# A change to a kernel

A Trainium2 kernel in raw Bass. Each change is traced through the code before it is run; then its result is given, and at the end why.

## The inputs

From the reference program:

~~~python
kernel_name = 'mk_conv_attn_hybrid_d2_conv_nhwc768_r4_7c8586'
~~~

The reference program's inputs, by name, type and shape:

~~~text
x: float32 [16, 16, 16, 192]
L0_conv_W1: float32 [192, 192]
L0_conv_b1: float32 [192]
L1_attn_ln_w: float32 [192]
L1_attn_ln_b: float32 [192]
L1_attn_W_hidden: float32 [768, 192]
L1_attn_b_hidden: float32 [768]
L1_attn_W_qk: float32 [32, 192]
L1_attn_b_qk: float32 [32]
L1_attn_gamma: float32 [2, 32]
L1_attn_beta: float32 [2, 32]
L1_attn_W_out: float32 [192, 384]
L1_attn_b_out: float32 [192]
L1_ffn_Wr: float32 [8, 192]
L1_ffn_Wi: float32 [8, 768, 192]
L1_ffn_bi: float32 [8, 768]
L1_ffn_Wo: float32 [8, 192, 768]
L1_ffn_bo: float32 [8, 192]
~~~

## The kernel

This version passes the check below. Parts that the changes do not touch are left out, as marked.

~~~python
from contextlib import ExitStack
import numpy as np
import concourse.bass as bass
from concourse import mybir
IMAGES, SIDE, D = 16, 16, 192
TOKENS = IMAGES * SIDE * SIDE
SEQ = SIDE * SIDE
P = 128
HALVES = SEQ // P
GROUPS = 32
GC = D // GROUPS
BLOCK = 3
# ... lines 13 to 15 left out
KC = 96
NKC = D // KC
# ... lines 18 to 20 left out
EXPERTS, FF = 8, 768
FCHUNKS = FF // P
KA = P
KB = D - P
BIAS_HI, BIAS_LO = KB, 96
KBB = BIAS_LO + 1
# ... lines 27 to 30 left out
REGION = TOKENS + P
SPARE = EXPERTS * REGION
ID, WEIGHT, DATA = 0, 1, 2
ROW = DATA + D
WIDE = D + KB
ROWS_P = TOKENS // P
TWO = 2 * P
HALF_TILES = (2 * TOKENS + EXPERTS * (P - 1)) // P
PAIRS = (HALF_TILES - EXPERTS) // 2
SINGLES = HALF_TILES - 2 * PAIRS
MOE_TILES = PAIRS + SINGLES
assert TWO == SEQ and PAIRS % 2 == 1 and SINGLES >= EXPERTS
MAX_PAIRS = TOKENS // TWO
FIRST_TILES = 7
FIRST_IMAGES = IMAGES - 4
IMAGE_PAIRS = IMAGES // 2
assert FIRST_TILES % 2 == 1 and FIRST_TILES < PAIRS
assert 2 * FIRST_IMAGES * SEQ - EXPERTS * (TWO - 1) > FIRST_TILES * TWO
LN_EPS = 1e-5
SCALED = IMAGES - 4
X_GROUPS = (1, 1, 2, 4, 8)
assert sum(X_GROUPS) == IMAGES
_WIDTHS = [("ident", P), ("ones", P), ("before", P), ("fwd0", 2 * FCH), ("fwd1", 2 * FCH),
# ... lines 54 to 60 stand in the diff
    CONST_W += _w
def shape_constants():
    c = np.zeros((P, CONST_W), np.float32)
    def put(name, a):
        lo, _ = CONST_AT[name]
        c[:a.shape[0], lo:lo + a.shape[1]] = a
    k, n = np.arange(BLOCK)[:, None], np.arange(BLOCK)[None, :]
# ... lines 68 to 81 left out
    assert not fwd[:P, FCH + FCH // 2:].any() and not fwd[P:, :FCH].any()
    put("ident", np.eye(P))
    put("ones", np.ones((P, P)))
    put("before", np.triu(np.ones((P, P)), 1))
    put("fwd0", fwd[:P, :2 * FCH])
    put("fwd1", fwd[P:, FCH:])
    put("inv0a", inv[:FCH, :P])
    put("inv0b", inv[FCH:2 * FCH, :P])
    put("inv1b", inv[FCH:2 * FCH, P:])
    put("inv1c", inv[2 * FCH:, P:])
    assert not inv[:FCH, P:].any() and not inv[2 * FCH:, :P].any()
    every = np.ones((P, 1))
    put("expert_no", every * np.arange(EXPERTS)[None])
    put("list_base", every * (np.arange(EXPERTS) * REGION)[None])
    put("tile_rows", every * (np.arange(TOKENS // P) * P)[None])
    put("pair_rows", every * (np.arange(MAX_PAIRS) * TWO)[None])
# ... lines 98 to 104 stand in the diff
def wait(eng, sem, value):
    if isinstance(value, int) and value <= 0:
        return
    eng.wait_ge(sem, value)
# ... lines 109 to 113 left out
        self.eng, self.sem, self.count, self.extra = eng, sem, 0, 0
# ... lines 115 to 117 left out
    def wait(self):
        self.eng.wait_ge(self.sem, self.count + self.extra)
    def link(self, ins):
        self.mark(ins)
        self.wait()
def pipeline(eng, step, first, last, ahead, behind, unroll=1, parity=False, chain=None, per=0, upto=None, skip=0):
    assert not parity or unroll == 2
    def run(i, odd):
        step(i, odd) if parity else step(i)
    n = last + 1 - behind
    lo, hi = behind + 1 + skip, (n if upto is None else upto) - ahead
    hi -= (hi - lo) % unroll
    for i in range(first, lo):
        run(i, i % 2)
    with eng.Fori(lo, hi - unroll + 1, unroll) as i:
        if chain:
            start = chain.count
            chain.extra = (i - lo) * per
        for u in range(unroll):
            run(i + u if u else i, (lo + u) % 2)
    if chain:
        assert chain.count - start == per * unroll, (chain.count - start, per)
        chain.count = start + per * (hi - lo)
        chain.extra = 0
    for i in range(hi, last + 1):
        run(i, i % 2)
def build(nc, x, consts, w1, b1, ln_w, ln_b, w_hid, w_qk, b_hid, b_qk, b_i, gamma, beta, w_out, w_out_t, b_out, b_col, w_r,
          w_i, w_o, b_o, out):
    f32, f32r, i32, bf16 = mybir.dt.float32, mybir.dt.float32r, mybir.dt.int32, mybir.dt.bfloat16
    ALU, ACT, AX = mybir.AluOpType, mybir.ActivationFunctionType, mybir.AxisListType
    ds = bass.ds
    lists = nc.dram_tensor("lists", (SPARE + TWO, ROW), f32, kind="Internal").ap()
    ctx = ExitStack()
    with ctx:
        def sb(name, shape, dt=f32):
            return ctx.enter_context(nc.sbuf_tensor(name, shape, dt))
        def sem(name):
            return ctx.enter_context(nc.semaphore(name))
        const = sb("const", [P, CONST_W])
        def K(name, rows=P):
            lo, hi = CONST_AT[name]
            return const[0:rows, lo:hi]
        w_o_sb = sb("w_o_sb", [P, EXPERTS, FCHUNKS, D])
        X = sb("X", [P, IMAGES * HALVES, D])
        moments = sb("moments", [P, IMAGES * HALVES, 2])
        slot_width = DATA + WIDE
        conv_only = sb("conv_only", [P, max(NKC * D + NFC * D, 4 * slot_width)])
        w1_sb = conv_only[0:KC + 1, 0:NKC * D].rearrange("p (k c) -> p k c", c=D)
        gsum = sb("gsum", [P, 2 * GROUPS])
        gsq = sb("gsq", [P, 2 * GROUPS])
        gmean = sb("gmean", [P, 2 * GROUPS])
        gvar = sb("gvar", [P, 2 * GROUPS])
# ... lines 170 to 178 stand in the diff
        table_first = sb("table_first", [P, GC])
        conv_stats = sb("conv_stats", [P, 2 * HALVES, 6])
        mom = sb("mom", [P, HALVES, 2])
# ... lines 182 to 187 left out
        a_scale = sb("a_scale", [P, IMAGES * HALVES])
        ln_sb = sb("ln_sb", [P, 2, 2])
        gb_sb = sb("gb_sb", [QK3, 6])
        b_out_sb = sb("b_out_sb", [P, D])
        w_r_sb = sb("w_r_sb", [KC, NKC, EXPERTS])
        rs1 = sb("rs1", [P, IMAGES * HALVES])
        ln_var = sb("ln_var", [P, IMAGES * HALVES])
        ln_neg = sb("ln_neg", [P, IMAGES * HALVES])
        ln_work = sb("ln_work", [P, IMAGES * HALVES])
        n_scale = sb("n_scale", [P, IMAGES * HALVES])
        n_bias = sb("n_bias", [P, IMAGES * HALVES])
# ... lines 199 to 211 left out
        xc_more = in_hT[:, 0:2 * HALVES * D].rearrange("p (a t c) -> p a t c", a=2, t=HALVES)
        xsq_more = in_hT[:, 2 * HALVES * D:3 * HALVES * D].rearrange("p (t c) -> p t c", t=HALVES)
        def squared(n):
            return xsq_more if n % 2 else xsq[:, :, :]
# ... lines 216 to 218 left out
        gateT, gatedT = (in_hT[:, at * HID // P * SEQ:(at + 1) * HID // P * SEQ].rearrange("p (k n) -> p k n", n=SEQ)
                         for at in (1, 2))
        simT = in_hT[:, 3 * HID // P * SEQ:3 * HID // P * SEQ + HALVES * SEQ].rearrange("p (t n) -> p t n", n=SEQ)
        assert HALVES * HID <= HID // P * SEQ
# ... lines 223 to 227 left out
        u_pow = sb("u_pow", [P, HALVES])
        minus_half = sb("minus_half", [P, HALVES])
        next_ids = sb("next_ids", [P, HALVES], i32)
# ... lines 231 to 238 stand in the diff
        sorted_logits = sb("sorted_logits", [P, HALVES, EXPERTS])
        sorted_experts = sb("sorted_experts", [P, HALVES, EXPERTS], mybir.dt.uint32)
        chosen = sb("chosen", [P, 2, HALVES * EXPERTS])
        in_row = sb("in_row", [P, EXPERTS], bf16)
        in_first = sb("in_first", [P, EXPERTS])
        picked = sb("picked", [P, 2, HALVES * EXPERTS])
        diff = sb("diff", [P, HALVES])
# ... lines 246 to 252 stand in the diff
        n_tiles = sb("n_tiles", [P, EXPERTS])
        t_end = sb("t_end", [P, EXPERTS])
        t_start = sb("t_start", [P, EXPERTS])
# ... lines 256 to 262 left out
        tile_expert = sb("tile_expert", [1, MOE_TILES], i32)
        tile_row = sb("tile_row", [1, MOE_TILES], i32)
        list_end = sb("list_end", [P, EXPERTS], i32)
        w_hi = sb("w_hi", [P, 2, SLICE], f32r)
        w_lo = sb("w_lo", [P, 2, SLICE], f32r)
        we_all = sb("we_all", [P, EXPERTS, 2 * FF])
        we_hi = sb("we_hi", [P, 2, 2 * FF], f32r)
        we_lo = sb("we_lo", [P, 2, 2 * FF], f32r)
# ... lines 271 to 273 left out
        def late_buffer(width, rows=P):
            at = late_at[0]
# ... lines 276 to 289 left out
        later_parts = (nA_hi, nA_lo, nB)
# ... lines 291 to 296 left out
        gate = sb("gate", [1, 3], i32)
        ps = ctx.enter_context(nc.psum_tensor("ps", [P, 8, 512], f32))
        ps_coef = ps[0:KC, 0:2, 0:NFC * FCH]
        ps_mix = ps[:, 2:4, :].rearrange("p b (k c) -> p (b k) c", c=256)[0:FCH, 0:NFC, 0:D]
        ps_conv = ps[:, 4, 0:HALVES * D].rearrange("p (t c) -> p t c", c=D)
        ps_gsum, ps_gsq = ps[:, 5, 0:2 * GROUPS], ps[:, 6, 0:2 * GROUPS]
        REACH = FCH + FCH // 2
        ps_nT = ps[:, 0, :].rearrange("p (k n) -> p k n", k=2)
        ps_z = ps[0:QK3, 1, 0:SEQ]
        ps_sim = ps[:, 1, :].rearrange("p (t n) -> p t n", t=HALVES)
        ps_v = ps[:, 2:4, 0:HID]
        ps_vr = ps[:, 2:4, 0:VR]
        ps_av = ps[:, 2:4, :].rearrange("p b (k n) -> p (b k) n", n=SEQ)[:, 0:HID // P, :]
        ps_gate = ps[:, 4:6, :].rearrange("p b (k n) -> p (b k) n", n=SEQ)[:, 0:HID // P, :]
        ps_out = ps[:, 6, 0:HALVES * OUT_W].rearrange("p (t c) -> p t c", c=OUT_W)
        ps_rows_before = ps[:, 7, 384:384 + EXPERTS]
        ps_rows_all = ps[:, 7, 448:448 + EXPERTS]
        ps_table = [ps[0:1, 7, 0:2 * P], ps[0:1, 4, 0:2 * P], ps[0:1, 5, 0:2 * P]]
        prep_at = np.cumsum([0, HID, QK, 2 * EXPERTS, HID // P * EXPERTS]).tolist()
# ... lines 316 to 321 stand in the diff
            return ps[:, bank, :].rearrange("p (k n) -> p k n", k=2)
        ps_y = ps[:, 6:8, 0:2 * D].rearrange("p b (t c) -> p b t c", c=D)
        ld_const, ld_rest, ld_w1, ld_attn, ld_exp = (sem(f"ld_{n}") for n in ("const", "rest", "w1", "attn", "exp"))
# ... lines 325 to 328 left out
        gate_open = [sem(f"gate_open_{n}") for n in ("even", "odd")]
        we_hi_done, we_done = sem("we_hi_done"), sem("we_done")
# ... lines 331 to 339 left out
        coef_ps, coef_done = sem("coef_ps"), sem("coef_done")
# ... lines 341 to 350 left out
        weights_done, l1_done, out_read = sem("weights_done"), sem("l1_done"), sem("out_read")
        u_var_done, u_pow_done, u_done = sem("u_var_done"), sem("u_pow_done"), sem("u_done")
        row_a_done, row_b_done = sem("row_a_done"), sem("row_b_done")
        in_row_done, prefix_ps, prefix_read, diff_done, tanh_done, slots_done = (
            sem(n) for n in ("in_row_done", "prefix_ps", "prefix_read", "diff_done", "tanh_done",
                             "slots_done"))
        ids_a_done, ids_b_done, scattered = sem("ids_a_done"), sem("ids_b_done"), sem("scattered")
        sum_done = sem("sum_done")
        stored, padded, padded_late = sem("stored"), sem("padded"), sem("padded_late")
        tiles_done, pads_ready = sem("tiles_done"), sem("pads_ready")
        sT_hi_done = sem("sT_hi_done")
        bias_hi_done = sem("bias_hi_done")
        ends_done, table_in, table_ps = sem("ends_done"), sem("table_in"), sem("table_ps")
        rows_in = [sem(f"rows_in_{n}") for n in ("even", "odd")]
        twin_done = sem("twin_done")
# ... lines 366 to 371 stand in the diff
        ATTN = dict(first=-1, last=IMAGES, ahead=4, behind=1, unroll=2)
        MOE = dict(first=1, last=MOE_TILES, ahead=1, behind=1, unroll=2, parity=True, upto=PAIRS)
        def rows_of(j):
            return 1 if isinstance(j, int) and j >= PAIRS else 2
        def added_before(j):
            if isinstance(j, int):
                return 32 * min(j, PAIRS) + 16 * max(j - PAIRS, 0)
            return j * 32
        def row_parts(j):
            return second_parts if isinstance(j, int) and j == 1 else later_parts
        def last_image(i):
            return isinstance(i, int) and i == IMAGES - 1
        def absent(i, n=IMAGES):
            return isinstance(i, int) and not 0 <= i < n
# ... lines 386 to 403 left out
        def pad_lists(eng, experts, done):
            eng.wait_ge(ends_done, 1)
            for e in experts:
                at = eng.value_load(list_end[0:1, e:e + 1], min_val=e * REGION, max_val=e * REGION + TOKENS)
                eng.dma_start(lists[ds(at, P), :], pad_rows[:, :]).then_inc(done, 16)
        @block.sync
        def _(sp):
            split = CONST_AT["ones"][1]
            sp.dma_start(const[:, 0:split], consts[:, 0:split]).then_inc(ld_const, 16)
            first = 0
            for n, (group, images) in enumerate(zip(ld_x, X_GROUPS)):
                here = slice(first * HALVES, (first + images) * HALVES)
                sp.dma_start(X[:, here, :], x[:, here, :]).then_inc(group, 16)
# ... lines 417 to 419 left out
                if n == 2:
# ... lines 421 to 429 left out
                    sp.dma_start(w_out_sb[:, :, 0:D], w_out).then_inc(ld_prep, 16)
# ... lines 431 to 440 left out
            sp.dma_start(out[TOKENS:TOKENS + P, :], pad_rows[:, DATA:ROW]).then_inc(stored, 16)
            for n in range(2):
                sp.dma_start(lists[SPARE + n * P:SPARE + (n + 1) * P, :], pad_rows[:, :]).then_inc(padded, 16)
            ov = out[0:TOKENS, :].rearrange("(p n) c -> p n c", p=P)
            def store(i):
                wait_alone(sp, t2_done, i + 1, ld_const)
                sp.dma_start(ov[:, tiles(i), :], X[:, tiles(i), :]).then_inc(stored, 16)
# ... lines 448 to 450 left out
            with sp.Fori(0, IMAGES - 2) as i:
                store(i)
            def load_tile(j, odd):
                at = sp.value_load(tile_row[0:1, ds(j, 1)], min_val=0, max_val=SPARE)
                n = rows_of(j)
                sp.dma_start(slot_rows[:, odd, 0:n, 0:ROW],
                             lists[ds(at, n * P), :].rearrange("(p t) c -> p t c", t=n)).then_inc(rows_in[odd], 16)
            sp.wait_ge(tiles_done, 2)
            sp.wait_ge(scattered, 16 * 2 * HALVES * FIRST_IMAGES)
            for j in range(2):
                load_tile(j, j)
            store(IMAGES - 2)
            def load_next(j, odd):
                wait_alone(sp, sT_ps, j - 1, ld_const)
                sp.wait_ge(meta_done, j - 1)
                load_tile(j, odd)
            for j in range(2, FIRST_TILES):
                if j == 4:
                    store(IMAGES - 1)
                load_next(j, j % 2)
                if j == 4:
                    pad_lists(sp, range(EXPERTS // 2), padded)
            sp.wait_ge(tiles_done, 6)
            sp.wait_ge(padded, 16 * (EXPERTS // 2 + 2))
            sp.wait_ge(padded_late, 16 * (EXPERTS // 2))
            sp.wait_ge(scattered, 16 * 2 * HALVES * IMAGES)
            load_next(FIRST_TILES, FIRST_TILES % 2)
            with sp.Fori(FIRST_TILES + 1, PAIRS - 1, 2) as j:
                for odd in range(2):
                    load_next(j + odd, odd)
            for j in range(PAIRS - 1, MOE_TILES):
                load_next(j, j % 2)
        @block.gpsimd
        def _(pool):
            chain = Chain(pool, pool_self)
            last_rows = ((coef[KC:KC + 1, NKC - 1, :], 1.0),
                         (nB_bias[KB:KBB - 1, :].bitcast(f32), 0.0),
                         (nB_bias[BIAS_HI:BIAS_HI + 1, :].bitcast(f32), 1.0),
                         (nB_bias[BIAS_LO:BIAS_LO + 1, :].bitcast(f32), 1.0))
            for n, (dst, value) in enumerate(last_rows):
# ... lines 491 to 494 left out
            def widen():
                pool.wait_ge(ld_hid, 16 * 4)
                pool.wait_ge(ld_prep, 16 * 6)
                for row in (BIAS_HI, BIAS_LO):
                    pool.tensor_copy(ln_b_wide[:, :, row:row + 1], ln_sb[:, 1, :].unsqueeze(2))
                for k in range(NKC):
                    last = pool.tensor_scalar(b_wide[:, k, :], K("ones", KC), b_col_sb[:, k:k + 1], None, ALU.mult)
                last.then_inc(wide_done, 1)
            def set_up_lists():
# ... lines 504 to 515 stand in the diff
            def centre(n):
                wait(pool, sq_done, n - 3)
                wait(pool, xn_done, n - 3)
                wait_alone(pool, gmean_done, n // 2 + 1, ld_const)
                pool.tensor_tensor(grouped(centred(n)), grouped(X[:, of_image(n), :]),
                                   over_channels(pair_group(gmean, n % 2)), ALU.subtract).then_inc(xc_done, 1)
            def scale(n):
                wait(pool, coef_ps, n)
                wait_alone(pool, grs_done, n // 2 + 1, ld_const)
                pool.tensor_tensor(grouped(xn[:, :, :]), grouped(centred(n)),
                                   over_channels(pair_group(grs[:, n // 2 % 2, :], n % 2)), ALU.mult).then_inc(xn_done, 1)
            def conv_step(p):
# ... lines 528 to 538 left out
                if p == 0:
                    widen()
                if p == IMAGE_PAIRS - 1:
# ... lines 542 to 580 stand in the diff
                n = rows_of(j)
                wait(pool, gate_open[odd], nth - 1)
                pool.wait_ge(y_done[odd], nth)
# ... lines 584 to 586 left out
                for t in range(n):
                    pool.indirect_dma_start(
                        out=out, out_offset=bass.IndirectOffsetOnAxis(ap=y_row[:, odd, t:t + 1], axis=0),
                        in_=y_sb[:, odd, t, :], in_offset=None, compute_op=ALU.add).then_inc(added, 16)
            for j in range(2):
                add_rows(j, j, 1)
            with pool.Fori(2, PAIRS // 2 + 1) as nth:
                for odd in range(2):
                    add_rows((nth - 1) * 2 + odd, odd, nth)
            for j in range(PAIRS - 1, MOE_TILES):
                add_rows(j, j % 2, j // 2 + 1)
        @block.scalar
        def _(act):
# ... lines 600 to 603 left out
            def normalise(i):
                wait(act, nT_ps, i)
                act.wait_ge(scales_done, 1 if isinstance(i, int) and i <= 2 else 2)
                for t in range(HALVES):
                    at = ds(i * HALVES + t, 1)
# ... lines 609 to 612 left out
            def weight_high_parts(k):
# ... lines 614 to 618 left out
                act.activation(w_hi[:, k, HID:VR], hid_in[:, k, HID:VR], ACT.Copy).then_inc(hi_done, 1)
            def bias_high_parts():
# ... lines 621 to 626 left out
                act.activation(b_qk_hi[lo, :].bitcast(f32r), ps_b_qk[lo, :], ACT.Copy).then_inc(bias_hi_done, 1)
            def gate_bias_high():
# ... lines 629 to 631 left out
                act.activation(b_hi[lo, VR:SLICE].bitcast(f32r), ps_b_hid[lo, :], ACT.Copy).then_inc(bias_hi_done, 1)
# ... lines 633 to 639 left out
            def keep_coef(n):
                act.wait_ge(coef_ps, n + 1)
                act.activation(coef[0:KC, :, :], ps_coef, ACT.Copy).then_inc(coef_done, 1)
# ... lines 643 to 666 left out
            def base_of(i):
                wait_alone(act, normed_done, i + 1, ld_const)
                for t in range(HALVES):
                    at = ds(i * HALVES + t, 1)
# ... lines 671 to 685 left out
            def weights_high(j, odd):
# ... lines 687 to 689 left out
                wait(act, h_ps, (j - 1) * (FCHUNKS // 2))
                for k in range(2):
                    here = slice(k * FF, (k + 1) * FF)
                    act.activation(we_hi[:, odd, here].unsqueeze(1), we_all[:, ds(e, 1), here],
                                   ACT.Copy).then_inc(we_hi_done, 1)
            def rows_high(j):
                n = rows_of(j) * P
                hi, _, both = row_parts(j)
                act.wait_ge(sT_ps, j + 1)
                act.activation(hi[:, 0:n], ps_sT(j)[:, 0, 0:n], ACT.Copy)
                act.activation(both[:, 0:n], ps_sT(j)[:, 1, 0:n], ACT.Copy).then_inc(sT_hi_done, 1)
            def gelu(j, odd):
                n = rows_of(j) * P
                e = act.value_load(tile_expert[0:1, ds(j, 1)], min_val=0, max_val=EXPERTS - 1)
                for b in range(FCHUNKS // 2):
                    act.wait_ge(h_ps, j * (FCHUNKS // 2) + b + 1)
# ... lines 706 to 709 left out
                    last.then_inc(h_done, 1)
            def attn_step(i, odd):
# ... lines 712 to 726 left out
                if last_image(i):
                    rows_high(0)
                    rows_high(1)
                    weights_high(1, 1)
                if last_image(r):
# ... lines 732 to 734 left out
                    rows_high(2)
                if not absent(i + 1):
                    act.wait_ge(nT_ps, i + 2)
                    act.activation(nB_bias[0:KB, :], ps_nT[0:KB, 1, :], ACT.Copy).then_inc(nB_bias_done, 1)
                    act.activation(n_hi[:, :, :], ps_nT, ACT.Copy).then_inc(nT_hi_done, 1)
                if not absent(i + 1) and not (isinstance(i, int) and i < 0):
                    base_of(i + 1)
                if not absent(i + 2) and not (isinstance(i, int) and i < 0):
                    normalise(i + 2)
                if not absent(i + 1):
                    act.wait_ge(z_ps, i + 2)
                    act.activation(zT[:, :], ps_z, ACT.Silu).then_inc(z_done, 1)
                    query_key_high(i + 1)
# ... lines 748 to 773 stand in the diff
            act.wait_ge(stored, 16 * (IMAGES + 1))
        @block.vector
        def _(dve):
            chain = Chain(dve, dve_self)
            INV_GROUP = 1.0 / (SEQ * GC)
            def token_moments(i):
                for t in range(HALVES):
                    last = dve.bn_stats(stats[:, t, :], X[:, ds(i * HALVES + t, 1), :])
# ... lines 782 to 785 left out
            def rsqrt(y, v, neg_half_v, work):
                chain.link(dve.tensor_scalar(y.bitcast(i32), v.bitcast(i32), -0.5, float(0x5F3759DF),
# ... lines 788 to 832 left out
            def group_sums(n):
                first = 0
# ... lines 835 to 846 left out
            def add_conv(n):
                dve.wait_ge(conv_ps, n + 1)
                dve.tensor_tensor(X[:, of_image(n), :], X[:, of_image(n), :], ps_conv, ALU.add).then_inc(conv_read, 1)
# ... lines 850 to 961 left out
            def choose(r):
# ... lines 963 to 971 left out
                first_two = sorted_experts[:, :, 0:2].rearrange("p t c -> p c t").unsqueeze(3).broadcast_to(four)
                numbers = K("expert_no").unsqueeze(1).unsqueeze(1).broadcast_to(four)
# ... lines 974 to 979 left out
            def count(r):
                dve.wait_ge(prefix_ps, r + 1)
# ... lines 982 to 998 stand in the diff
            def count_tiles(ends, firsts, rows_short, before, per):
                steps = "tile_rows" if per == P else "pair_rows"
                n_regions = (P, EXPERTS, TOKENS // per)
                more = over[:, :, 0:TOKENS // per]
# ... lines 1003 to 1005 left out
                chain.link(dve.tensor_tensor(more, n_list[:, :].unsqueeze(2).broadcast_to(n_regions),
                                             K(steps).unsqueeze(1).broadcast_to(n_regions), ALU.is_gt))
                chain.link(dve.tensor_reduce(n_tiles[:, :], more, AX.X, ALU.add))
                chain.link(dve.tensor_tensor_scan(t_end[:, :], K("ones")[:, 0:EXPERTS], n_tiles[:, :],
                                                  float(before), ALU.mult, ALU.add))
            def list_tiles(firsts, per, out_n):
                at = "tile_at" if per == P else "pair_at"
                dve.tensor_scalar(table_parts[:, 1, :], t_end[:, :], K("tile_no"), None, ALU.is_le)
                chain.link(dve.tensor_tensor(t_start[:, :], t_end[:, :], n_tiles[:, :], ALU.subtract))
                dve.scalar_tensor_tensor(base[:, :], t_start[:, :], -float(per), firsts, ALU.mult, ALU.add)
                chain.link(dve.tensor_scalar(started[:, :], t_start[:, :], K("tile_no"), None, ALU.is_le))
# ... lines 1017 to 1019 left out
                dve.tensor_reduce(table[:, out_n, :], table_parts[:, :, :], AX.X, ALU.add).then_inc(table_in, 1)
# ... lines 1021 to 1025 left out
            def store_table(n, lo, hi, from_lo):
                here = slice(from_lo, from_lo + hi - lo)
# ... lines 1028 to 1032 left out
            def finish_tokens(r, odd):
                dve.wait_ge(out_ps, r + 1)
                dve.wait_ge(base_done, r + 1)
                dve.tensor_tensor(X[:, tiles(r), :], X[:, tiles(r), :], ps_out[:, :, 0:D], ALU.add).then_inc(t2_done, 1)
# ... lines 1037 to 1071 left out
            def weights_low(j, odd):
                e = dve.value_load(tile_expert[0:1, ds(j, 1)], min_val=0, max_val=EXPERTS - 1)
                for k in range(2):
                    here = slice(k * FF, (k + 1) * FF)
# ... lines 1076 to 1078 left out
                last.then_inc(we_done, 1)
            def rows_low(j, odd):
                n = rows_of(j)
                hi, lo, both = row_parts(j)
# ... lines 1083 to 1085 left out
                dve.tensor_tensor(both[KB:P, 0:n * P], turned[KB:P, 1, 0:n * P], both[KB:P, 0:n * P].bitcast(f32),
                                  ALU.subtract).then_inc(sT_done, 1)
                dve.tensor_copy(meta[:, ds(j, 1), 0:n, :],
                                slot_rows[:, odd, 0:n, ID:WEIGHT + 1].bitcast(i32).unsqueeze(1)).then_inc(meta_done, 1)
            def attn_step(i, odd):
# ... lines 1091 to 1107 left out
                if not absent(i):
                    dve.wait_ge(gate_done, i + 1)
                    for k, (lo, hi) in enumerate(((0, 2), (2, 3))):
# ... lines 1111 to 1113 left out
                if not absent(r):
# ... lines 1115 to 1118 left out
                if not absent(r):
# ... lines 1120 to 1124 left out
                if not absent(i + 1):
                    query_key(i + 1)
                if isinstance(i, int) and i == 0:
                    first_scales(SCALED * HALVES, IMAGES * HALVES)
# ... lines 1129 to 1135 stand in the diff
                    list_tiles(K("list_base"), TWO, 0)
                    after_pairs(list_first[:, :], K("list_base"), FIRST_TILES)
# ... lines 1138 to 1144 stand in the diff
                    twin(j + 1, 1 - odd)
                    weights_low(j + 1, 1 - odd)
                    rows_low(j + 1, 1 - odd)
                if isinstance(j, int) and j == 2:
                    count_tiles(list_at[:, :], list_first[:, :], P, FIRST_TILES, TWO)
                    list_tiles(list_first[:, :], TWO, 1)
                    after_pairs(single_first[:, :], list_first[:, :], PAIRS)
                if isinstance(j, int) and j == 3:
                    count_tiles(list_at[:, :], single_first[:, :], 0, 0, P)
                    list_tiles(single_first[:, :], P, 2)
                if isinstance(j, int) and j == 4:
                    dve.wait_ge(table_ps, 2)
                    store_table(1, FIRST_TILES, PAIRS, FIRST_TILES)
                    store_table(2, PAIRS, MOE_TILES, 0)
                if not absent(j - 1, MOE_TILES):
                    p = j - 1
                    n = rows_of(p)
                    e = dve.value_load(tile_expert[0:1, ds(p, 1)], min_val=0, max_val=EXPERTS - 1)
                    weights = [meta[:, ds(p, 1), t, 1:2].bitcast(f32).rearrange("p a b -> p (a b)") for t in range(n)]
# ... lines 1164 to 1179 left out
        def _(pe):
            pe.wait_ge(ld_const, 16)
            pe.wait_ge(ones_set, 4)
            def mm(dst, lhsT, rhs, start=True, stop=True):
                return pe.matmul(dst, lhsT, rhs, start=start, stop=stop)
# ... lines 1185 to 1193 left out
            def transpose_normed(i):
                pe.wait_ge(normed_done, i + 1)
                for t in range(HALVES):
                    here = slice(t * P, (t + 1) * P)
# ... lines 1198 to 1224 left out
            def mix(n):
                pe.wait_ge(coef_done, n + 1)
                for f in range(NFC):
                    for k in range(NKC):
                        rows = KC + (k == NKC - 1)
# ... lines 1230 to 1232 left out
            def transform(n):
# ... lines 1234 to 1239 left out
                last.then_inc(coef_ps, 1)
            def inverse(n):
# ... lines 1242 to 1246 left out
                mm(ps_conv[:, 1, :], K("inv1c", FCH), mixed[:, 2, :], False, True).then_inc(conv_ps, 1)
            def conv_step(p):
# ... lines 1249 to 1274 left out
                if in_pairs(p + 2):
                    pe.wait_ge(gsq_in, 2 * (p + 3))
                    wait(pe, gsq_read, p + 2)
                    mm(ps_gsq, K("ones"), gsq[:, :]).then_inc(gsq_done, 1)
                if in_pairs(p + 3):
                    pe.wait_ge(gsum_in, 2 * (p + 4))
                    wait(pe, gmean_done, p + 3)
                    mm(ps_gsum, K("ones"), gsum[:, :]).then_inc(gsum_done, 1)
# ... lines 1283 to 1287 left out
            def products(dst, hi, lo, columns, n_first, at=slice(0, SEQ)):
                wA, wB, wA_lo, wB_lo = hi[:, 0, columns], hi[:, 1, columns], lo[:, 0, columns], lo[0:KBB, 1, columns]
                pairs = ((wA, nA_hi[:, at]), (wA, nA_lo[:, at]), (wB, nB[:, at]), (wB_lo, nB_bias[:, at]),
                         (wA_lo, nA_hi[:, at]))
                for n, (w, x_part) in enumerate(pairs):
                    lhsT, rhs = (x_part, w) if n_first else (w, x_part)
                    last = mm(dst, lhsT, rhs, n == 0, n == len(pairs) - 1)
                return last
            def z_product(i):
                pe.wait_ge(nT_done, i + 1)
                pe.wait_ge(nB_bias_done, i + 1)
                products(ps_z, w_qk_hi, w_qk_lo, slice(0, QK3), False).then_inc(z_ps, 1)
            def gates(c):
                return products(ps_gate[:, c, :], w_hi, w_lo, slice(VR + c * P, VR + (c + 1) * P), False)
            def attend(c):
# ... lines 1303 to 1318 stand in the diff
                    a, b = (slice(k * FF + f * P, k * FF + (f + 1) * P) for k in range(2))
                    pairs = ((we_hi[:, odd, a], hi[:, 0:n]), (we_hi[:, odd, a], lo[:, 0:n]),
                             (we_hi[:, odd, b], both[:, 0:n]), (we_lo[:, odd, b], both[:, 0:n]),
                             (we_lo[:, odd, a], hi[:, 0:n]))
                    for k, (w, x_part) in enumerate(pairs):
                        last = mm(ps_h[:, f // 2, f % 2, 0:n], w, x_part, k == 0, k == len(pairs) - 1)
                    if f % 2:
                        last.then_inc(h_ps, 1)
                return e
            def turn_tile(j, odd):
                n = rows_of(j)
                pe.wait_ge(twin_done, j + 1)
                for t in range(n):
                    here = slice(t * P, (t + 1) * P)
                    last = turn_rows(ps_sT(j), slot_rows[:, odd, t, DATA:], here)
                last.then_inc(sT_ps, 1)
            def output_product(p, odd, e):
                if isinstance(p, int) and p == 0:
                    pe.wait_ge(ld_exp, 16 * EXPERTS)
                if e is None:
                    e = pe.value_load(tile_expert[0:1, ds(p, 1)], min_val=0, max_val=EXPERTS - 1)
                pe.wait_ge(h_done, (p + 1) * (FCHUNKS // 2))
                wait(pe, y_read, p - 1)
                for t in range(rows_of(p)):
                    for f in range(FCHUNKS):
                        last = mm(ps_y[:, odd, t, :], hT[:, odd, f, t * P:(t + 1) * P], w_o_sb[:, ds(e, 1), f, :],
                                  f == 0, f == FCHUNKS - 1)
                last.then_inc(y_ps, 1)
            def attn_step(i):
# ... lines 1348 to 1387 left out
                if not absent(i):
                    wait(pe, out_read, i)
                    pe.wait_ge(gated_done, 2 * i + 2)
                    for t in range(HALVES):
                        for c in range(HID // P):
                            last = mm(ps_out[:, t, :], gatedT[:, c, t * P:(t + 1) * P], w_out_sb[:, c, :],
                                      c == 0, c == HID // P - 1)
                    last.then_inc(out_ps, 1)
                if not absent(r):
                    pe.wait_ge(in_row_done, r + 1)
                    wait(pe, prefix_read, r)
                    mm(ps_rows_before, before_bf[:, :], in_row[:, :])
                    mm(ps_rows_all, ones_bf[:, :], in_row[:, :]).then_inc(prefix_ps, 1)
            pipeline(pe, attn_step, **ATTN)
            def moe_step(j, odd):
                e = None
                if not absent(j, MOE_TILES):
                    e = input_product(j, odd)
                if not absent(j + 1, MOE_TILES):
                    turn_tile(j + 1, 1 - odd)
                if isinstance(j, int) and j == 2:
                    pe.wait_ge(prefix_read, IMAGES)
                if isinstance(j, int) and j == 4:
# ... lines 1411 to 1420 stand in the diff
           L1_ffn_Wr, L1_ffn_Wi, L1_ffn_bi, L1_ffn_Wo, L1_ffn_bo):
    import concourse.bacc as bacc
    from concourse.bass_utils import run_bass_kernel_spmd
    def packed(w, rows):
        w = np.asarray(w)
        w = w.reshape(*w.shape[:-1], w.shape[-1] // rows, rows)
        w = np.swapaxes(w, -3, -2)
        return np.ascontiguousarray(np.moveaxis(w, -1, 0))
    def three_times(v):
        q, k = np.asarray(v)
        return np.ascontiguousarray(np.stack([np.concatenate([q, q, q]), np.concatenate([k, k, k]),
                                              np.concatenate([q, k, q])], axis=1))
    def columns(v):
        v = np.asarray(v)
        return np.ascontiguousarray(np.stack([v[0:KA], np.tile(v[KA:D], 2)], axis=1))
    def two_parts(w):
        w = np.swapaxes(np.asarray(w), -1, -2)
        low = w[..., KA:D, :]
        return np.stack([w[..., 0:KA, :], np.concatenate([low, low], axis=-2)], axis=-3)
# ... lines 1440 to 1468 left out
    rows = r.results[0]["out_rows"][:TOKENS].reshape(P, ROWS_P, D).swapaxes(0, 1)
    return np.ascontiguousarray(rows).reshape(IMAGES, SIDE, SIDE, D)
~~~

## The check

Each version is built for the chip and then run in the instruction-level simulator with its race detector on. The run must end, and the outputs must be finite and agree with the reference within bounds. A version can fail by a data race, a semaphore race, a deadlock, NaN or inf, wrong values, a read of memory that it has not written, or a refusal by the build. The simulator fills memory that was never written with NaN and refuses most reads of bytes that still belong to an earlier tile.

## Change 1, to the kernel above

~~~diff
--- before.py
+++ after.py
@@ -54,7 +54,7 @@
            ("inv0a", P), ("inv0b", P), ("inv1b", P), ("inv1c", P), ("expert_no", EXPERTS),
            ("list_base", EXPERTS), ("tile_rows", TOKENS // P), ("pair_rows", MAX_PAIRS), ("tile_no", 1),
            ("tile_at", 1), ("pair_at", 1),
-           ("ids", HALVES), ("pad_id", 1), ("bias_rows", KBB)]
+           ("ids", 2 * HALVES), ("pad_id", 1), ("bias_rows", KBB)]
 CONST_AT, CONST_W = {}, 0
 for _n, _w in _WIDTHS:
     CONST_AT[_n] = (CONST_W, CONST_W + _w)
@@ -98,7 +98,7 @@
     put("pair_at", np.arange(P)[:, None] * TWO - SPARE)
     put("tile_no", np.arange(P)[:, None])
     put("tile_at", np.arange(P)[:, None] * P - SPARE)
-    put("ids", np.arange(P)[:, None] * ROWS_P + np.arange(HALVES)[None] - HALVES)
+    put("ids", np.arange(P)[:, None] * ROWS_P + np.arange(2 * HALVES)[None] - 2 * HALVES)
     put("pad_id", TOKENS + np.arange(P)[:, None])
     put("bias_rows", np.isin(np.arange(KBB), (BIAS_HI, BIAS_LO))[None].astype(np.float32))
     return c
@@ -170,9 +170,9 @@
         grs = sb("grs", [P, 2, 2 * GROUPS])
         gneg = sb("gneg", [P, 2 * GROUPS])
         newton = sb("newton", [P, 2 * GROUPS])
-        xsq = sb("xsq", [P, HALVES, D])
+        more_rows = sb("more_rows", [P, 2, HALVES * ROW])
+        xsq, xn = (more_rows[:, n, 0:HALVES * D].rearrange("p (t c) -> p t c", c=D) for n in range(2))
         xc = sb("xc", [P, 2, HALVES, D])
-        xn = sb("xn", [P, HALVES, D])
         coef = sb("coef", [KC + 1, NKC, NFC * FCH])
         mixed = conv_only[0:FCH, NKC * D:(NKC + NFC) * D].rearrange("p (k c) -> p k c", c=D)
         stats = sb("stats", [P, HALVES, 6])
@@ -231,8 +231,9 @@
         from_base = sb("from_base", [P, 2, HALVES, EXPERTS])
         both_parts = sb("both_parts", [P, HALVES, EXPERTS])
         mean_left = sb("mean_left", [P, HALVES])
-        row_a = sb("row_a", [P, HALVES, ROW])
-        row_b = sb("row_b", [P, HALVES, ROW])
+        row_a, row_b = sb("row_a", [P, HALVES, ROW]), sb("row_b", [P, HALVES, ROW])
+        rows_a, rows_b = ((first, more_rows[:, n, :].rearrange("p (t c) -> p t c", c=ROW))
+                          for n, first in enumerate((row_a, row_b)))
         before_bf = sb("before_bf", [P, P], bf16)
         ones_bf = sb("ones_bf", [P, P], bf16)
         logits = sb("logits", [P, HALVES, EXPERTS])
@@ -246,7 +247,7 @@
         tanh_d = sb("tanh_d", [P, HALVES])
         list_at = sb("list_at", [P, EXPERTS])
         slot = sb("slot", [P, HALVES, EXPERTS])
-        slots = sb("slots", [P, 2, HALVES], i32)
+        slots = sb("slots", [P, 2, 2, HALVES], i32)
         pad_rows = sb("pad_rows", [P, ROW])
         n_list = sb("n_list", [P, EXPERTS])
         over = sb("over", [P, EXPERTS, TOKENS // P])
@@ -316,6 +317,10 @@
         ps_b_hid, ps_b_qk = ps[0:KBB, 7, 0:HID], ps[0:KBB, 7, prep_at[1]:prep_at[2]]
         ps_sums = ps[:, 7, prep_at[2]:prep_at[3]].rearrange("p (n e) -> p n e", n=2)
         ps_out_r = ps[:, 7, prep_at[3]:prep_at[4]].rearrange("p (c e) -> p c e", e=EXPERTS)
+        HALF_FF = FF // 2
+        ps_rows_h = ps[:, 4:6, 0:HALF_FF]
+        rows_h = X[:, 0:FF // D, :].rearrange("p t c -> p (t c)")
+        assert FF % D == 0
         ps_h = ps[:, 0:FCHUNKS // 2, :].rearrange("p b (c n) -> p b c n", c=2)
         def ps_sT(j):
             bank = {0: 0, 1: 5}.get(j, 3) if isinstance(j, int) else 3
@@ -366,6 +371,7 @@
         sT_ps, sT_done, meta_done, h_ps, h_done, y_ps, y_read, added = (
             sem(n) for n in ("sT_ps", "sT_done", "meta_done", "h_ps", "h_done",
                              "y_ps", "y_read", "added"))
+        rows_h_ps, rows_h_done = sem("rows_h_ps"), sem("rows_h_done")
         y_done = [sem(f"y_done_{n}") for n in ("even", "odd")]
         block = ctx.enter_context(nc.Block())
         CONV_STEPS = range(-3, IMAGE_PAIRS + 1)
@@ -504,12 +510,15 @@
                 chain.link(pool.memset(pad_rows[:, :], 0.0))
                 chain.link(pool.memset(gate[:, :], 0))
                 chain.link(pool.memset(minus_half[:, :], -0.5))
-                chain.link(pool.memset(next_ids[:, :], HALVES))
+                chain.link(pool.memset(next_ids[:, :], 2 * HALVES))
                 pool.wait_ge(ld_rest, 16)
                 chain.link(pool.tensor_copy(pad_rows[:, ID:ID + 1].bitcast(i32), K("pad_id")))
                 pool.tensor_copy(list_at[:, :], K("list_base")).then_inc(pads_ready, 1)
-                for rows in (row_a, row_b):
-                    chain.link(pool.tensor_copy(rows[:, :, ID:ID + 1].bitcast(i32), K("ids").unsqueeze(2)))
+                pool.wait_ge(coef_ps, IMAGES)
+                for odd in range(2):
+                    here = K("ids")[:, odd * HALVES:(odd + 1) * HALVES].unsqueeze(2)
+                    for rows in (rows_a[odd], rows_b[odd]):
+                        chain.link(pool.tensor_copy(rows[:, :, ID:ID + 1].bitcast(i32), here))
                 chain.link(pool.tensor_copy(before_bf[:, :], K("before")))
                 pool.tensor_copy(ones_bf[:, :], K("ones")).then_inc(bf_set, 1)
                 pool.wait_ge(bf_set, 1)
@@ -542,39 +551,39 @@
                     set_up_lists()
             for p in CONV_STEPS:
                 conv_step(p)
-            def put_rows(c, rows):
+            def put_rows(c, rows, odd):
                 for t in range(HALVES):
                     pool.indirect_dma_start(
-                        out=lists, out_offset=bass.IndirectOffsetOnAxis(ap=slots[:, c, t:t + 1], axis=0),
+                        out=lists, out_offset=bass.IndirectOffsetOnAxis(ap=slots[:, odd, c, t:t + 1], axis=0),
                         in_=rows[:, t, :], in_offset=None).then_inc(scattered, 16)
-            def attn_step(i):
-                r = i - 1
+            def attn_step(i, odd):
+                r, of = i - 1, 1 - odd
                 if not absent(i):
                     whole = X[:, tiles(i), :]
                     wait_alone(pool, sum_done, i + 1, ld_const)
                     pool.tensor_tensor(whole, whole, b_out_sb[:, :].unsqueeze(1).broadcast_to((P, HALVES, D)),
                                        ALU.add).then_inc(base_done, 1)
                 if not absent(r):
-                    wait(pool, scattered, r * (16 * 2 * HALVES))
-                    for rows, ids_done in ((row_a, ids_a_done), (row_b, ids_b_done)):
+                    wait(pool, scattered, (r - 1) * (16 * 2 * HALVES))
+                    for rows, ids_done in ((rows_a[of], ids_a_done), (rows_b[of], ids_b_done)):
                         ids = rows[:, :, ID:ID + 1].bitcast(i32)
                         pool.tensor_tensor(ids, ids, next_ids[:, :].unsqueeze(2), ALU.add).then_inc(ids_done, 1)
                     wait_alone(pool, row_a_done, r + 1, ld_const)
-                    pool.tensor_copy(row_b[:, :, DATA:ROW], row_a[:, :, DATA:ROW]).then_inc(row_b_done, 1)
+                    pool.tensor_copy(rows_b[of][:, :, DATA:ROW], rows_a[of][:, :, DATA:ROW]).then_inc(row_b_done, 1)
                     wait_alone(pool, ids_a_done, r + 1, ld_const)
                     pool.wait_ge(ids_b_done, r + 1)
                     pool.wait_ge(row_b_done, r + 1)
                     pool.wait_ge(weights_done, r + 1)
                     pool.wait_ge(slots_done, r + 1)
-                    put_rows(0, row_a)
+                    put_rows(0, rows_a[of], of)
                 if not absent(i):
                     wait_alone(pool, u_var_done, i + 1, ld_const)
                     wait(pool, u_done, i)
                     pool.tensor_tensor(u_pow[:, :], u_var[:, :], minus_half[:, :], ALU.pow).then_inc(u_pow_done, 1)
                 if not absent(r):
-                    put_rows(1, row_b)
+                    put_rows(1, rows_b[of], of)
             pool.wait_ge(ld_attn, 16 * 5)
-            pipeline(pool, attn_step, **ATTN)
+            pipeline(pool, attn_step, **ATTN, parity=True, skip=2)
             pad_lists(pool, range(EXPERTS // 2, EXPERTS), padded_late)
             pool.wait_ge(stored, 16 * (IMAGES + 1))
             def add_rows(j, odd, nth):
@@ -748,26 +757,35 @@
                 if isinstance(i, int) and i < 0:
                     normalise(i + 2)
                 if not absent(r):
-                    wait(act, scattered, r * (16 * 2 * HALVES))
                     act.wait_ge(diff_done, r + 1)
                     act.activation(tanh_d[:, :], diff[:, :], ACT.Tanh, scale=0.5).then_inc(tanh_done, 1)
+                    wait(act, scattered, (r - 1) * (16 * 2 * HALVES))
                     wait_alone(act, u_done, r + 1, ld_const)
                     for t in range(HALVES):
                         at = ds(r * HALVES + t, 1)
-                        last = act.activation(row_a[:, t, DATA:ROW].unsqueeze(1), X[:, at, :], ACT.Identity,
+                        last = act.activation(rows_a[1 - odd][:, t, DATA:ROW].unsqueeze(1), X[:, at, :], ACT.Identity,
                                               bias=u_bias[:, t:t + 1], scale=u_scale[:, t:t + 1])
                     last.then_inc(row_a_done, 1)
                 if last_image(i + 1):
                     act.wait_ge(ld_wi, 16 * EXPERTS)
                     act.wait_ge(tiles_done, 2)
                     weights_high(0, 0)
-            pipeline(act, attn_step, **ATTN, parity=True)
+            pipeline(act, attn_step, **ATTN, parity=True, skip=2)
+            def keep_rows_h(j):
+                if j == PAIRS:
+                    act.wait_ge(stored, 16 * (IMAGES + 1))
+                act.wait_ge(rows_h_ps, j - PAIRS + 1)
+                act.activation(rows_h.rearrange("p (b c) -> p b c", b=2), ps_rows_h, ACT.Copy).then_inc(rows_h_done, 1)
             def moe_step(j, odd):
                 if not absent(j + 1, MOE_TILES):
                     weights_high(j + 1, 1 - odd)
+                if rows_of(j) == 1 and not absent(j, MOE_TILES):
+                    keep_rows_h(j)
+                    if not absent(j + 1, MOE_TILES):
+                        rows_high(j + 1)
                 if not absent(j, MOE_TILES):
                     gelu(j, odd)
-                if not absent(j + 1, MOE_TILES):
+                if rows_of(j) == 2 and not absent(j + 1, MOE_TILES):
                     rows_high(j + 1)
             pipeline(act, moe_step, **dict(MOE, first=2), skip=4)
             act.wait_ge(added, added_before(MOE_TILES))
@@ -982,17 +1000,17 @@
                 chain.link(dve.tensor_tensor(slot[:, 0, :], list_at[:, :], ps_rows_before, ALU.add))
                 dve.tensor_tensor(slot[:, 1, :], slot[:, 0, :], in_first[:, :], ALU.add)
                 dve.tensor_tensor(list_at[:, :], list_at[:, :], ps_rows_all, ALU.add).then_inc(prefix_read, 1)
-            def place(r):
+            def place(r, odd):
                 wait_alone(dve, prefix_read, r + 1, ld_const)
-                wait(dve, scattered, r * (16 * 2 * HALVES))
+                wait(dve, scattered, (r - 1) * (16 * 2 * HALVES))
                 both = slot[:, :, :].rearrange("p t e -> p (t e)").unsqueeze(1).broadcast_to(
                     (P, 2, HALVES * EXPERTS))
                 chain.link(dve.tensor_tensor(picked[:, :, :], chosen[:, :, :], both, ALU.mult))
                 with nc.allow_low_precision(reason="whole numbers below 2**24"):
-                    dve.tensor_reduce(slots[:, :, :], picked[:, :, :].rearrange("p c (t e) -> p c t e", e=EXPERTS),
+                    dve.tensor_reduce(slots[:, odd, :, :], picked[:, :, :].rearrange("p c (t e) -> p c t e", e=EXPERTS),
                                       AX.X, ALU.add).then_inc(slots_done, 1)
                 dve.wait_ge(tanh_done, r + 1)
-                for rows, sign in ((row_a, 0.5), (row_b, -0.5)):
+                for rows, sign in ((rows_a[odd], 0.5), (rows_b[odd], -0.5)):
                     last = dve.tensor_scalar(rows[:, :, WEIGHT:WEIGHT + 1], tanh_d[:, :].unsqueeze(2), sign, 0.5,
                                              ALU.mult, ALU.add)
                 last.then_inc(weights_done, 1)
@@ -1129,7 +1147,7 @@
                     second_scales(SCALED * HALVES, IMAGES * HALVES)
                 if not absent(r):
                     count(r)
-                    place(r)
+                    place(r, 1 - odd)
                 if isinstance(i, int) and i == FIRST_IMAGES:
                     count_tiles(list_at[:, :], K("list_base"), TWO - 1, 0, TWO)
                 if isinstance(i, int) and i == FIRST_IMAGES + 1:
@@ -1138,7 +1156,7 @@
             dve.wait_ge(ld_attn, 16 * 5)
             dve.wait_ge(pads_ready, 1)
             dve.wait_ge(ld_rest, 16)
-            pipeline(dve, attn_step, **ATTN, parity=True, chain=chain, per=9)
+            pipeline(dve, attn_step, **ATTN, parity=True, chain=chain, per=9, skip=2)
             dve.tensor_copy(list_end[:, :], list_at[:, :]).then_inc(ends_done, 1)
             def moe_step(j, odd):
                 if not absent(j + 1, MOE_TILES) and not (isinstance(j, int) and j == 1):
@@ -1303,16 +1321,40 @@
                 for t in range(HALVES):
                     last = mm(ps_av[:, c, :], v_sb[:, t, c * P:(c + 1) * P], attnT[:, t, :], t == 0, t == HALVES - 1)
                 return last
-            def last_tile(j):
-                return isinstance(j, int) and j == MOE_TILES - 1
+            def input_product_by_rows(j, odd):
+                hi, lo, both = (part[:, 0:P] for part in later_parts)
+                e = None
+                pe.wait_ge(we_done, j + 1)
+                pe.wait_ge(sT_done, j + 1)
+                wait(pe, rows_h_done, j - PAIRS)
+                for b in range(2):
+                    if b:
+                        e = pe.value_load(tile_expert[0:1, ds(j - 1, 1)], min_val=0, max_val=EXPERTS - 1)
+                    at, at_b = (slice(k * FF + b * HALF_FF, k * FF + (b + 1) * HALF_FF) for k in range(2))
+                    pairs = ((hi, we_hi[:, odd, at]), (lo, we_hi[:, odd, at]), (both, we_hi[:, odd, at_b]),
+                             (both, we_lo[:, odd, at_b]), (hi, we_lo[:, odd, at]))
+                    for k, (x_part, w) in enumerate(pairs):
+                        last = mm(ps_rows_h[:, b, :], x_part, w, k == 0, k == len(pairs) - 1)
+                last.then_inc(rows_h_ps, 1)
+                return e
+            def turn_rows_h(j):
+                pe.wait_ge(rows_h_done, j - PAIRS + 1)
+                for f in range(FCHUNKS):
+                    if f % 2 == 0:
+                        wait(pe, h_done, (j - 1) * (FCHUNKS // 2) + f // 2 + 1)
+                    last = pe.transpose(ps_h[:, f // 2, f % 2, 0:P], rows_h[:, f * P:(f + 1) * P], K("ident"))
+                    if f % 2:
+                        last.then_inc(h_ps, 1)
             def input_product(j, odd):
+                if rows_of(j) == 1:
+                    return input_product_by_rows(j, odd)
                 n = rows_of(j) * P
                 hi, lo, both = row_parts(j)
                 pe.wait_ge(we_done, j + 1)
                 pe.wait_ge(sT_done, j + 1)
                 e = None
                 for f in range(FCHUNKS):
-                    if f == 3 and not absent(j - 1, MOE_TILES) and not last_tile(j):
+                    if f == 3 and not absent(j - 1, MOE_TILES):
                         e = pe.value_load(tile_expert[0:1, ds(j - 1, 1)], min_val=0, max_val=EXPERTS - 1)
                     if f % 2 == 0:
                         wait(pe, h_done, (j - 1) * (FCHUNKS // 2) + f // 2 + 1)
@@ -1411,10 +1453,10 @@
                     turn_table((1, 2))
                 if isinstance(j, int) and j == FIRST_TILES - 2:
                     pe.wait_ge(tiles_done, 6)
-                if not absent(j - 1, MOE_TILES) and not last_tile(j):
+                if not absent(j - 1, MOE_TILES):
                     output_product(j - 1, 1 - odd, e)
-                if last_tile(j + 1):
-                    output_product(j, odd, None)
+                if rows_of(j) == 1 and not absent(j, MOE_TILES):
+                    turn_rows_h(j)
             pipeline(pe, moe_step, **dict(MOE, first=2), skip=4)
 def kernel(x, L0_conv_W1, L0_conv_b1, L1_attn_ln_w, L1_attn_ln_b, L1_attn_W_hidden, L1_attn_b_hidden,
            L1_attn_W_qk, L1_attn_b_qk, L1_attn_gamma, L1_attn_beta, L1_attn_W_out, L1_attn_b_out,
~~~

### Trace

1. Hunks in order.
 - `ids` goes from 2 to 4 columns, offset by `-2 * HALVES`.
 - `xsq` and `xn` become views of a new `more_rows` [P, 2, 388].
 - `rows_a` and `rows_b` are pairs: the old `row_a`/`row_b` and the two halves of `more_rows`.
 - `slots` gains a parity dimension.
 - `ps_rows_h` is banks 4 and 5, 384 columns each; `rows_h` is X[:, 0:4, :].
 - New semaphores are `rows_h_ps` and `rows_h_done`.
 - `set_up_lists` waits `coef_ps` >= IMAGES, then seeds four id columns; `next_ids` becomes 4.
 - Pool, ACT and DVE take buffers by image parity, wait `scattered` >= (r - 1) * 64 instead of r * 64, and use `skip=2`.
 - ACT moves the tanh ahead of its scatter wait.
 - Single MoE tiles compute h by rows, copy it to X, then transpose it into `ps_h`.
 - The last-tile special case on PE is removed.

2. Ids. `of = 1 - odd`, where odd is i % 2, equals r % 2. For r=0 the buffer is 0, columns -4 and -3, plus 4: 0 and 1. For r=1 buffer 1 holds -2 and -1, plus 4: 2 and 3. For r=2 buffer 0 gives 4 and 5. The sequence matches the image's two tiles, so ids are right.

3. Loop bounds. ATTN has first -1, last 16, so n = 16; lo = 1 + 1 + 2 = 4, hi = 16 - 4 = 12. The Fori covers 4..11 in twos; -1..3 and 12..16 are unrolled. lo is even, so the parity passed as `(lo + u) % 2` is that of i. In the loop r - 1 begins at 2, so the symbolic wait is never zero. The numbers of `chain.link` calls in `place` and `count` do not change, so `per=9` holds. The special cases at i=12 and 13 remain integers.

4. Do `more_rows` bytes still serve the convolution when ids are seeded? `pool.wait_ge(coef_ps, IMAGES)` needs 16 transforms, and each transform is the PE consumer of `xn`. `xsq` readers precede gsq, `grs_done` and `scale` in the chain of waits, so they are over too. Can that wait block `scale`? The call stands at the end of `conv_step(7)`; the placement of `scale` lies in left-out lines 528-538, so nothing is concluded from it. `pads_ready` is incremented before the new wait, so SP's DMAs of the spare rows do not depend on it.

5. The scatter count. Each image issues four DMAs in `put_rows`, each `.then_inc(scattered, 16)`, so 64 per image. Before the change, pool waited for r * 64 before working on image r, so no scatter of image r was issued until every earlier one had landed. Now it waits `(r - 1) * (16 * 2 * HALVES)`.
 Run: r=0 and r=1 wait for nothing, so pool issues image 0's four DMAs at i=1 and image 1's four at i=2. At i=3, r=2, the wait is `scattered >= 64` with up to 128 outstanding increments. Does anything force image 0's 64 to be the ones that arrive?
 Pool's waits between are `sum_done`, `ids_a_done`, `ids_b_done`, `row_a_done`, `row_b_done`, `weights_done`, `slots_done`, `u_var_done` and `u_done`, besides `ld_const`; none follows a scatter's completion. ACT and DVE at r=1 also wait for nothing on `scattered`.

6. Could queue order close that? The Trainium skill's DMA page says a SWDGE DMA posts +1 from each of 16 engines that finish independently, that nothing orders DMAs across engines, and that with two DMAs in flight on one semaphore a count can be met by the later DMA's early completions; it advises one semaphore per in-flight slot. So 64 can be, for example, 60 from image 0 and 4 from image 1. The three waiters would then rewrite `rows_a[0]`, `rows_b[0]` and `slots[:, 0]` while an image 0 scatter is unfinished. Program order on pool is issue order only. The suspicion stands.

7. Does the same arise elsewhere? SP waits `scattered >= 16 * 2 * HALVES * FIRST_IMAGES` = 768. Earlier, image 12 could not be scattered until 768 had been reached, so the value was exact. Now image 12 needs only 704, so its increments can help fill 768 while image 11's rows are not all in `lists`; the tile loads behind this wait can then read them. The final wait of 1024 is the full total and is safe. The kernel elsewhere separates in-flight loads by parity (`rows_in_even`, `rows_in_odd`), but `scattered` is one semaphore.

8. The moved tanh. It overwrites `tanh_d` after `diff_done >= r + 1`. The DVE reads of `tanh_d` for r - 1 come before that diff on an in-order engine, which the skill calls strict FIFO. That holds.

9. Single tiles. HALF_TILES = (8192 + 1016) // 128 = 71, PAIRS = 31, SINGLES = 9, MOE_TILES = 40. At j=31 PE writes banks 4 and 5 (1536 bytes of 2048 each). `ps_h` uses banks 0-2, `ps_sT` bank 3 from tile 2 on (bank 0 for tile 0, bank 5 for tile 1), `ps_y` banks 6-7, and the table users of 4 and 5 finish near j=4. `wait(pe, rows_h_done, 0)` returns; at j=32 it waits 1, after ACT's copy of tile 31.

10. Is X free for `rows_h`? `keep_rows_h(31)` waits `stored` for 17 DMAs, all that increment it in the printed lines (16 images and the spare rows), so the stores have read X. A rewrite at j=32 comes after `gelu(31)`, which waited h_ps 96, posted after the transposes of 31 read `rows_h`.

11. Does the MoE order deadlock? PE at 31: rows product, `turn_tile(32)`, output of 30, then `turn_rows_h(31)` waiting `rows_h_done` 1. ACT at 31: `weights_high(32)` needs h_ps 93, given by tile 30; the copy needs `rows_h_ps` 1, already posted; `rows_high(32)` needs `sT_ps` 33, posted by `turn_tile(32)`. Then gelu follows the transposes. No cycle. `rows_high(32)` overwrites `later_parts` after tile 31's products finished. At j=40 PE runs only the output of 39 with e None, and loads it itself.

12. Operands: f32r by f32r products of N=384, and an fp32 transpose with fp32 identity into PSUM, are legal. SBUF growth is tens of bytes.

13. Ranking: the first place met is the wait for 64 at r=2 on pool, ACT and DVE, which increments of two images can meet; the SP wait for 768 follows, with possible data races behind both. Buffers were doubled without doubling the semaphore. The forecast is a semaphore race on `scattered`; the chance of a pass rests on the checker treating scatters of one queue as ordered.

Verdict before the run: it fails with a semaphore race (chance of passing: 22 in 100).

### Result

The version failed with a semaphore race.

~~~text
SemaphoreRace: Pool (I-787) waits for semaphore $181 scattered >= 64, which can be met by Pool (I-739) (incremented it to 16), Pool (I-742) (incremented it to 32), Pool (I-749) (incremented it to 48), Pool (I-752) (incremented it to 64) and also by Pool (I-769) (incremented it to 80), Pool (I-772) (incremented it to 96), Pool (I-779) (incremented it to 112), Pool (I-782) (incremented it to 128): on hardware the wait may pass after either.
~~~

## Trying a fix

Steps 5 to 7 found this. The message's `scattered >= 64` is pool's wait at r=2: I-739 to I-752 are image 0's four scatters, I-769 to I-782 image 1's. Two parity semaphores make each buffer's count exact and also mend the ACT, DVE and SP waits.

~~~diff
--- before.py
+++ after.py
@@ -360,5 +360,6 @@
             sem(n) for n in ("in_row_done", "prefix_ps", "prefix_read", "diff_done", "tanh_done",
                              "slots_done"))
-        ids_a_done, ids_b_done, scattered = sem("ids_a_done"), sem("ids_b_done"), sem("scattered")
+        ids_a_done, ids_b_done = sem("ids_a_done"), sem("ids_b_done")
+        scattered = [sem(f"scattered_{n}") for n in ("even", "odd")]
         sum_done = sem("sum_done")
         stored, padded, padded_late = sem("stored"), sem("padded"), sem("padded_late")
@@ -463,5 +464,6 @@
                              lists[ds(at, n * P), :].rearrange("(p t) c -> p t c", t=n)).then_inc(rows_in[odd], 16)
             sp.wait_ge(tiles_done, 2)
-            sp.wait_ge(scattered, 16 * 2 * HALVES * FIRST_IMAGES)
+            for landed in scattered:
+                sp.wait_ge(landed, 16 * 2 * HALVES * (FIRST_IMAGES // 2))
             for j in range(2):
                 load_tile(j, j)
@@ -480,5 +482,6 @@
             sp.wait_ge(padded, 16 * (EXPERTS // 2 + 2))
             sp.wait_ge(padded_late, 16 * (EXPERTS // 2))
-            sp.wait_ge(scattered, 16 * 2 * HALVES * IMAGES)
+            for landed in scattered:
+                sp.wait_ge(landed, 16 * 2 * HALVES * (IMAGES // 2))
             load_next(FIRST_TILES, FIRST_TILES % 2)
             with sp.Fori(FIRST_TILES + 1, PAIRS - 1, 2) as j:
@@ -556,5 +559,5 @@
                     pool.indirect_dma_start(
                         out=lists, out_offset=bass.IndirectOffsetOnAxis(ap=slots[:, odd, c, t:t + 1], axis=0),
-                        in_=rows[:, t, :], in_offset=None).then_inc(scattered, 16)
+                        in_=rows[:, t, :], in_offset=None).then_inc(scattered[odd], 16)
             def attn_step(i, odd):
                 r, of = i - 1, 1 - odd
@@ -565,5 +568,5 @@
                                        ALU.add).then_inc(base_done, 1)
                 if not absent(r):
-                    wait(pool, scattered, (r - 1) * (16 * 2 * HALVES))
+                    wait(pool, scattered[of], (r - of) * (16 * HALVES))
                     for rows, ids_done in ((rows_a[of], ids_a_done), (rows_b[of], ids_b_done)):
                         ids = rows[:, :, ID:ID + 1].bitcast(i32)
@@ -760,5 +763,5 @@
                     act.wait_ge(diff_done, r + 1)
                     act.activation(tanh_d[:, :], diff[:, :], ACT.Tanh, scale=0.5).then_inc(tanh_done, 1)
-                    wait(act, scattered, (r - 1) * (16 * 2 * HALVES))
+                    wait(act, scattered[1 - odd], (r - (1 - odd)) * (16 * HALVES))
                     wait_alone(act, u_done, r + 1, ld_const)
                     for t in range(HALVES):
@@ -1003,5 +1006,5 @@
             def place(r, odd):
                 wait_alone(dve, prefix_read, r + 1, ld_const)
-                wait(dve, scattered, (r - 1) * (16 * 2 * HALVES))
+                wait(dve, scattered[odd], (r - odd) * (16 * HALVES))
                 both = slot[:, :, :].rearrange("p t e -> p (t e)").unsqueeze(1).broadcast_to(
                     (P, 2, HALVES * EXPERTS))
~~~

Before image r, its parity has r // 2 images at 64 each, which is (r - parity) * 32, and image r's scatters come after all three waits. SP waits for 384, then 512, on both; images 12 and 13 are issued only after 384 has landed on theirs. One semaphore is added. The remaining risks are a left-out user of `scattered` and a fault hidden in the MoE part; neither looks likely. Chance of passing: 82 in 100.

The patched version passed the check.

The run confirms that no fault is left that the check can see, the single-tile MoE part included; the patched version was not run on a chip. The patch cures the fault: the newer image counts on the other semaphore. It gives up nothing of the change: two images may still be in flight, at the cost of one more semaphore.

## Why change 1 failed

A count proves that the DMAs it counts have landed only if no increment of a DMA that it leaves out can help fill it. The Trainium skill's DMA page gives the reason: the engines finish independently, so a shared semaphore lets a wait pass early. Before the change, `r * (16 * 2 * HALVES)` kept image r unissued until every earlier scatter had landed. A chip could be harmed: `rows_a`, `rows_b` and `slots` could be rewritten while image 0 is still being read (not run).

The trace in hindsight. The forecast of the trace was right. Steps 5 and 6 decided it and hold. Step 4 rested on left-out lines for the readers of `xn` and `xsq`, and step 8 for where `diff_done` is incremented; the patched version keeps both arrangements and passes. Step 7's second fault, SP's wait for 768 that image 12 could help fill, is not named by the message and was not run alone. The patched version lacks it: SP waits for 384 on each semaphore, and images 12 and 13 are each issued only after that same 384 on theirs. The doubt in step 13 is settled: for this wait the checker does not treat the increments of scatters of one queue as ordered.

To carry over. When a change relaxes a DMA-completion wait so that a newer transfer may be in flight, check whether the newer transfer's increments can help fill the count waited for. If so, give each in-flight slot its own semaphore, or order the newer transfer after the wait or after the increments that the wait counts.
